# Seven PE-selected columns per chunk instead of eight, and PE selection steps paced by the Pool gathers

A Trainium2 kernel in raw Bass, reviewed for correctness before it was run.

## The reference

~~~python
import numpy as np
import jax
import jax.numpy as jnp
def _softmax(x, axis=-1):
    return jax.nn.softmax(x, axis=axis)
def _gelu(x):
    return jax.nn.gelu(x, approximate=True)
def _silu(x):
    return jax.nn.silu(x)
def _sigmoid(x):
    return jax.nn.sigmoid(x)
def _layernorm(x, axis=-1, eps=1e-05):
    m = jnp.mean(x, axis=axis, keepdims=True)
    v = jnp.var(x, axis=axis, keepdims=True)
    return (x - m) / jnp.sqrt(v + eps)
def _scatter_add(tgt, idx, src, axis=0):
    return tgt.at[idx].add(src)
def _segment_sum(src, seg, n):
    return jax.ops.segment_sum(src, seg, n)
kernel_name = 'mk_gnn_preln_d2_gnn_r8_315edd'
def setup_inputs(seed: int=0):
    np.random.seed(seed)
    _w = jnp.asarray
    def _rec_inputs():
        import jax
        import jax.numpy as jnp
        _gk = jax.random.key(seed)
        x = 0.0001712 + 1 * jax.random.normal(jax.random.fold_in(_gk, 1), (12500, 16), jnp.float32)
        _s = jax.random.randint(jax.random.fold_in(_gk, 2), (200000,), 0, 12500, jnp.int32)
        _d = jax.random.randint(jax.random.fold_in(_gk, 3), (200000,), 0, 12500, jnp.int32)
        _loop = jnp.arange(12500, dtype=jnp.int32)
        src = jnp.concatenate([_s, _d, _loop])
        dst = jnp.concatenate([_d, _s, _loop])
        _o = jnp.argsort(dst, stable=True)
        src = src[_o]
        dst = dst[_o]
        edge_attr_8 = 0.000714719 + 1.00021 * jax.random.normal(jax.random.fold_in(_gk, 12), (412500, 8), jnp.float32)
        edge_weight1 = jax.random.uniform(jax.random.fold_in(_gk, 14), (412500, 1), jnp.float32, 0.0, 1)
        return (x, src, dst, edge_attr_8, edge_weight1)
    x, src, dst, edge_attr_8, edge_weight1 = _rec_inputs()
    def _L0_gnn_setup():
        import jax, jax.numpy as jnp
        import numpy as np
        N_NODES = 6250
        N_EDGES = 50000
        D = 16
        E_FEAT = 8
        N_LAYERS = 3
        BN_EPS = 1e-05
        def _nnconv(x, src, dst, edge_attr, ew, eb, rw, rb):
            W = (edge_attr @ ew + eb).reshape(edge_attr.shape[0], x.shape[1], rw.shape[1])
            xj = x[src]
            msg = jnp.einsum('ei,eio->eo', xj, W)
            agg = jax.ops.segment_sum(msg, dst, num_segments=x.shape[0])
            return agg + x @ rw + rb
        def _batchnorm(x, gamma, beta):
            mean = jnp.mean(x, axis=0)
            var = jnp.mean(jnp.square(x - mean), axis=0)
            return (x - mean) * jax.lax.rsqrt(var + BN_EPS) * gamma + beta
        key = jax.random.key(seed)
        ks = jax.random.split(key, 12)
        x = jax.random.normal(ks[0], (N_NODES, D), dtype=jnp.float32)
        edge_index = jax.random.randint(ks[1], (2, N_EDGES), 0, N_NODES, dtype=jnp.int64)
        edge_attr = jax.random.normal(ks[2], (N_EDGES, E_FEAT), dtype=jnp.float32)
        s = 0.1
        edge_w = jax.random.normal(ks[3], (N_LAYERS, E_FEAT, D * D), dtype=jnp.float32) * s
        edge_b = jax.random.normal(ks[4], (N_LAYERS, D * D), dtype=jnp.float32) * s
        root_w = jax.random.normal(ks[5], (N_LAYERS, D, D), dtype=jnp.float32) * s
        root_b = jax.random.normal(ks[6], (N_LAYERS, D), dtype=jnp.float32) * s
        bn_gamma = jnp.ones((N_LAYERS - 1, D), dtype=jnp.float32)
        bn_beta = jnp.zeros((N_LAYERS - 1, D), dtype=jnp.float32)
        pred_w = jax.random.normal(ks[7], (D, D), dtype=jnp.float32) * s
        pred_b = jax.random.normal(ks[8], (D,), dtype=jnp.float32) * s
        return {'x': x, 'edge_index': edge_index, 'edge_attr': edge_attr, 'edge_w': edge_w, 'edge_b': edge_b, 'root_w': root_w, 'root_b': root_b, 'bn_gamma': bn_gamma, 'bn_beta': bn_beta, 'pred_w': pred_w, 'pred_b': pred_b}
    _L0_gnn_all = _L0_gnn_setup()
    _L0_gnn_in = {k: v for k, v in _L0_gnn_all.items() if k in ('edge_w', 'edge_b', 'root_w', 'root_b', 'bn_gamma', 'bn_beta', 'pred_w', 'pred_b')}
    del _L0_gnn_all
    def _L1_gnn_setup():
        import jax, jax.numpy as jnp
        import numpy as np
        N_NODES = 25000
        N_RAND_EDGES = 800000
        D = 16
        key = jax.random.key(seed)
        k1, k2, k3, k4, k5, k6 = jax.random.split(key, 6)
        inputs = jax.random.normal(k1, (N_NODES, D), dtype=jnp.float32)
        src_r = jax.random.randint(k2, (N_RAND_EDGES,), 0, N_NODES, dtype=jnp.int32)
        dst_r = jax.random.randint(k3, (N_RAND_EDGES,), 0, N_NODES, dtype=jnp.int32)
        loop = jnp.arange(N_NODES, dtype=jnp.int32)
        src = jnp.concatenate([src_r, loop])
        dst = jnp.concatenate([dst_r, loop])
        E = src.shape[0]
        timestamp = jax.random.uniform(k4, (E, 1), dtype=jnp.float32)
        W = jax.random.normal(k5, (D, D), dtype=jnp.float32) * (1.0 / np.sqrt(D))
        b = jax.random.normal(k6, (D,), dtype=jnp.float32) * 0.01
        return {'inputs': inputs, 'timestamp': timestamp, 'W': W, 'b': b, 'src': src, 'dst': dst}
    _L1_gnn_all = _L1_gnn_setup()
    _L1_gnn_in = {k: v for k, v in _L1_gnn_all.items() if k in ('W', 'b')}
    del _L1_gnn_all
    return {'x': x, 'src': src, 'dst': dst, 'edge_attr_8': edge_attr_8, 'edge_weight1': edge_weight1, 'L0_gnn_edge_w': _L0_gnn_in['edge_w'], 'L0_gnn_edge_b': _L0_gnn_in['edge_b'], 'L0_gnn_root_w': _L0_gnn_in['root_w'], 'L0_gnn_root_b': _L0_gnn_in['root_b'], 'L0_gnn_bn_gamma': _L0_gnn_in['bn_gamma'], 'L0_gnn_bn_beta': _L0_gnn_in['bn_beta'], 'L0_gnn_pred_w': _L0_gnn_in['pred_w'], 'L0_gnn_pred_b': _L0_gnn_in['pred_b'], 'L1_gnn_W': _L1_gnn_in['W'], 'L1_gnn_b': _L1_gnn_in['b']}
def reference(x, src, dst, edge_attr_8, edge_weight1, L0_gnn_edge_w, L0_gnn_edge_b, L0_gnn_root_w, L0_gnn_root_b, L0_gnn_bn_gamma, L0_gnn_bn_beta, L0_gnn_pred_w, L0_gnn_pred_b, L1_gnn_W, L1_gnn_b):
    import jax
    import jax.numpy as jnp
    def _L0_gnn_ref(x, edge_index, edge_attr, edge_w, edge_b, root_w, root_b, bn_gamma, bn_beta, pred_w, pred_b):
        import jax, jax.numpy as jnp
        import numpy as np
        N_NODES = 6250
        N_EDGES = 50000
        D = 16
        E_FEAT = 8
        N_LAYERS = 3
        BN_EPS = 1e-05
        def _nnconv(x, src, dst, edge_attr, ew, eb, rw, rb):
            W = (edge_attr @ ew + eb).reshape(edge_attr.shape[0], x.shape[1], rw.shape[1])
            xj = x[src]
            msg = jnp.einsum('ei,eio->eo', xj, W)
            agg = jax.ops.segment_sum(msg, dst, num_segments=x.shape[0])
            return agg + x @ rw + rb
        def _batchnorm(x, gamma, beta):
            mean = jnp.mean(x, axis=0)
            var = jnp.mean(jnp.square(x - mean), axis=0)
            return (x - mean) * jax.lax.rsqrt(var + BN_EPS) * gamma + beta
        src, dst = (edge_index[0], edge_index[1])
        h = x
        for i in range(N_LAYERS - 1):
            h = _nnconv(h, src, dst, edge_attr, edge_w[i], edge_b[i], root_w[i], root_b[i])
            h = _batchnorm(h, bn_gamma[i], bn_beta[i])
            h = jax.nn.relu(h)
        h = _nnconv(h, src, dst, edge_attr, edge_w[-1], edge_b[-1], root_w[-1], root_b[-1])
        h = jax.nn.relu(h)
        return h @ pred_w + pred_b
    def _L1_gnn_ref(inputs, timestamp, W, b, src, dst):
        import jax, jax.numpy as jnp
        import numpy as np
        N_NODES = 25000
        N_RAND_EDGES = 800000
        D = 16
        msg = inputs[src] * timestamp
        h = jax.ops.segment_max(msg, dst, num_segments=inputs.shape[0])
        return h @ W.T + b
    edge_index = jnp.stack([src, dst])
    h = jnp.maximum(_layernorm(x, axis=-1), 0.0)
    x = x + _L0_gnn_ref(h, edge_index, edge_attr_8, L0_gnn_edge_w, L0_gnn_edge_b, L0_gnn_root_w, L0_gnn_root_b, L0_gnn_bn_gamma, L0_gnn_bn_beta, L0_gnn_pred_w, L0_gnn_pred_b)
    h = jnp.maximum(_layernorm(x, axis=-1), 0.0)
    x = x + _L1_gnn_ref(h, edge_weight1, L1_gnn_W, L1_gnn_b, src, dst)
    return x
_drawn_inputs = setup_inputs
def setup_inputs(seed=0):
    import zlib
    import numpy as np
    out = dict(_drawn_inputs(seed))
    spreads = {'L0_gnn_bn_gamma': (1.0, 0.2), 'L0_gnn_bn_beta': (0.0, 0.1)}
    factors = {'L0_gnn_root_b': 7.875, 'L1_gnn_b': 8.0}
    for name, (base, spread) in spreads.items():
        noise = np.random.default_rng([zlib.crc32(name.encode()), seed]).standard_normal(out[name].shape)
        drawn = base * np.exp(spread * noise) if base else spread * noise
        out[name] = jnp.asarray(drawn.astype(out[name].dtype))
    for name, factor in factors.items():
        out[name] = (out[name] * factor).astype(out[name].dtype)
    return out
~~~

## The kernel before

This version passed the check below.

Parts that the change does not touch are left out, as marked.

~~~python
import numpy as np
import concourse.bass as bass
from concourse import mybir
from contextlib import ExitStack
F32, BF16, F16, I32 = mybir.dt.float32, mybir.dt.bfloat16, mybir.dt.float16, mybir.dt.int32
F32R = mybir.dt.float32r
ALU = mybir.AluOpType
ACT = mybir.ActivationFunctionType
AX = mybir.AxisListType
P = 128
N, D, EF, E, LAYERS = 12500, 16, 8, 412500, 3
FB = EF + 1
ROW = FB * D
NB = -(-N // P)
NPAD = NB * P
LAST = N - (NB - 1) * P
T = 26
CHUNKS = 124
STREAM = T * CHUNKS
EPAD = P * STREAM
SLOTS = 2
GB = 7
GROUPS = NB // GB
CW = ROW + D
PER_BANK = 512 // CW
TP = 8
TH = 5
HALVES = ((0, TH), (TH, TP))
TG = T - TP
ZONES = 4
NEAR = 25
BANKS = 4
HEAD = 4
W0, W1, W2 = 104, 64, 62
PE_EDGES = TP * P
FAR = 2.0 ** 90
BIG = 1.5e38
LN_EPS = BN_EPS = 1e-5
assert EPAD >= E and E > (P - 1) * STREAM and GROUPS * GB == NB and GROUPS % SLOTS == 0
assert CHUNKS % SLOTS == 0 and CHUNKS <= P and ZONES * NEAR >= NB and TH * D <= P
assert W0 * W1 * W2 == EPAD and STREAM % W2 == 0
class Count:
    def __init__(self, sem):
        self.sem, self.n = sem, 0
def build(nc, io):
    ctx = ExitStack()
    def sb(name, shape, dt=F32):
        return ctx.enter_context(nc.sbuf_tensor(name, shape, dt))
    def sem(name):
        return Count(ctx.enter_context(nc.semaphore(name)))
    def slots(make, name, *a):
        return [make(f"{name}{s}", *a) for s in range(SLOTS)]
    with ctx:
        conv_table = nc.dram_tensor("conv_table", (NPAD, ROW), F32, kind="Internal").ap()
        max_table = nc.dram_tensor("max_table", (NPAD, D), F32, kind="Internal").ap()
        scanned = nc.dram_tensor("scanned", (EPAD, D), F32, kind="Internal").ap()
        key_rows = nc.dram_tensor("key_rows", (CHUNKS, PE_EDGES), F16, kind="Internal").ap()
        near_rows = nc.dram_tensor("near_rows", (CHUNKS, PE_EDGES), F16, kind="Internal").ap()
# ... lines 59 to 98 left out
        G = slots(sb, "gathered", [P, T, ROW])
# ... lines 100 to 112 left out
        dst = G[1][:, :, :].rearrange("p t c -> p (t c)")[:, 0:STREAM].bitcast(I32)
        pe_src, pe_tmp = (t[0:CHUNKS, :, :].rearrange("p b d -> p (b d)")[:, 0:PE_EDGES].bitcast(I32)
                          for t in (agg, tmp))
        hs = slots(sb, "hs", [P, GB * D + 1])
        hT = slots(sb, "hT", [GB * D + 1, P])
        rows = slots(sb, "rows", [P, GB, ROW])
        pT = [ctx.enter_context(nc.psum_tensor(f"pT{s}", [P, 512], F32)) for s in range(SLOTS)]
        pY = [ctx.enter_context(nc.psum_tensor(f"pY{s}", [P, 3, 512], F32)) for s in range(SLOTS)]
        pE = pY[0]
        pG = [b[:, 0:NEAR * D] for b in (pY[0][:, 2, :], pY[1][:, 0, :], pY[1][:, 1, :], pY[1][:, 2, :])]
        s_first = sem("s_first")
        s_in = sem("s_in")
        s_w = sem("s_w")
        s_init = sem("s_init")
        s_free = slots(sem, "s_free")
        s_idx = slots(sem, "s_idx")
        s_run = slots(sem, "s_run")
        s_runfree = slots(sem, "s_runfree")
        s_step = sem("s_step")
        s_found = sem("s_found")
        s_hs = slots(sem, "s_hs")
        s_tr = slots(sem, "s_tr")
        s_hT = slots(sem, "s_hT")
        s_mm = slots(sem, "s_mm")
        s_rows = slots(sem, "s_rows")
        s_rowsfree = slots(sem, "s_rowsfree")
        s_keys = sem("s_keys")
        s_hotk = slots(sem, "s_hotk")
        s_gath = sem("s_gath")
        s_pick = sem("s_pick")
        s_xt = sem("s_xt")
        s_xeT = sem("s_xeT")
        s_prod = sem("s_prod")
        s_rowsG = sem("s_rowsG")
        s_abs = sem("s_abs")
        s_v = sem("s_v")
        s_p = sem("s_p")
        s_a = sem("s_a")
        s_tab = sem("s_tab")
        s_out = sem("s_out")
        tick = {e: sem(f"s_tick_{e}") for e in ("pool", "act", "dve", "pe", "sp")}
        programs = {e: [] for e in ("sync", "gpsimd", "scalar", "vector", "tensor")}
        def on(engine):
            return programs[engine].append
        def gate(eng, who, s, value):
            eng.wait_ge(s.sem, value)
            if who in ("pool", "act", "sp"):
                eng.sem_inc(tick[who].sem, 1)
        def bump(s, n=1):
            s.n += n
            return s.n
        first_loads = [(node_id, io["node_id"]), (row_first, io["row_first"]), (dst, io["dst"]), (x, io["x"]),
                       (ident, io["ident"]), (conv_w, io["conv_w"][0])]
        loads = [(pe_src, io["pe_src"]), (src, io["src"]), (lanes, io["lanes"]),
                 (real, io["real"]), (lin_w, io["lin_w"]), (gamma, io["gamma"]), (beta, io["beta"]),
                 (edge_i, io["borders"]), (zone_lane, io["zone_lane"]), (near_mask, io["near_mask"]),
                 (row_i, io["borders_row"]), (edge_w, io["edge_w"][0])]
        def sync_start(e):
            for lot, s in ((first_loads, s_first), (loads, s_in)):
                for tile, ap in lot:
                    e.dma_start(tile[tuple(slice(None) for _ in tile.shape)], ap).then_inc(s.sem, 16)
        on("sync")(sync_start)
        bump(s_in, 16 * len(loads))
        IN_ALL = s_in.n
        FIRST_ALL = bump(s_first, 16 * len(first_loads))
# ... lines 178 to 183 left out
        INIT_ALL = 2 + 2 * SLOTS
        zone_f = nears[0][0:CHUNKS, :]
        def vector_start(e):
            e.memset(ones[:, :], 1.0).then_inc(s_init.sem, 1)
            for s in range(SLOTS):
                e.memset(hs[s][:, :], 1.0).then_inc(s_init.sem, 1)
                e.memset(run[s][:, :, :], 0.0).then_inc(s_init.sem, 1)
                e.sem_inc(s_free[s].sem, 1)
                if TP < 2 * TH:
                    e.memset(xe[s][:, TP * D:], 0.0)
                e.memset(parts[s][:, NB:ZONES * NEAR, :].bitcast(F32), 0.0)
            e.memset(carry[:, D:D + 1], 1.0).then_inc(s_init.sem, 1)
# ... lines 196 to 200 left out
        def vector_masks(e):
# ... lines 202 to 224 left out
            step(e, e.tensor_scalar(pe_tmp, pe_tmp, 7, None, ALU.logical_shift_right))
            step(e, e.tensor_copy(keys[1][0:CHUNKS, :], pe_tmp))
            step(e, e.tensor_scalar(pe_src, pe_src, P - 1, None, ALU.bitwise_and))
            e.scalar_tensor_tensor(keys[0][0:CHUNKS, :], zone_f, float(P), pe_src, ALU.mult,
                                   ALU.add).then_inc(s_v.sem, 1)
        on("vector")(vector_start)
        on("vector")(vector_same)
        def masks_and_keys():
            on("vector")(vector_masks)
            v = bump(s_v)
            def sync_keys(e):
                e.wait_ge(s_v.sem, v)
                for ap, half in ((key_rows, keys[0]), (near_rows, keys[1])):
                    e.dma_start(ap, half[0:CHUNKS, :]).then_inc(s_keys.sem, 16)
                e.wait_ge(s_keys.sem, 32)
            on("sync")(sync_keys)
        def credits(name, engine, counts):
            def f(e):
                for c in counts:
                    e.sem_inc(c.sem, 1)
            on(engine)(f)
            for c in counts:
# ... lines 247 to 249 left out
        credits("sp", "sync", s_runfree + s_rowsfree)
        credits("pe", "tensor", s_tr + s_mm + [s_prod])
        credits("dve", "vector", [s_pick] * BANKS)
        s_pick.n = BANKS
# ... lines 254 to 260 left out
        def norm_relu():
            a0 = s_a.n
            bump(s_a)
            bump(s_v)
            v0 = s_v.n
            def vec(e):
# ... lines 267 to 283 left out
        def publish_h():
            bump(s_v)
            on("vector")(lambda e: e.memset(sink[:, :], 0.0).then_inc(s_v.sem, 1))
        def node_product(weights, width, out_fn, store, wait_weights=None):
            v_ready = s_v.n
            b = {k: [c.n for c in cs] for k, cs in
                 dict(hs=s_hs, tr=s_tr, hT=s_hT, mm=s_mm, rows=s_rows, rf=s_rowsfree).items()}
            per_bank = 512 // width if width * GB > 512 else GB
            pieces = [(k, min(per_bank, GB - k)) for k in range(0, GB, per_bank)]
            store_sems = slots(sem, f"s_store{len(programs['sync'])}_") if store else None
# ... lines 294 to 314 left out
            def pe_turn(e, i, s):
                gate(e, "pe", s_hs[s], i + (b["hs"][s] + 1))
                e.transpose(pT[s][0:GB * D + 1, 0:P], hs[s][:, :], ident[:, :]).then_inc(s_tr[s].sem, 1)
            def pe_pair(e, i, more):
                for s in range(SLOTS):
                    gate(e, "pe", s_hT[s], i + (b["hT"][s] + 1))
                    if more:
                        pe_turn(e, i + 1, s)
                    gate(e, "pe", s_rows[s], i + b["rows"][s])
                    for n, (k, m) in enumerate(pieces):
                        ins = e.matmul(pY[s][:, n, 0:m * width], hT[s][:, :],
                                       weights[:, k * width:(k + m) * width], start=True, stop=True)
                    ins.then_inc(s_mm[s].sem, 1)
            def pe(e):
                if wait_weights is not None:
                    e.wait_ge(wait_weights[0].sem, wait_weights[1])
# ... lines 331 to 334 left out
                pe_pair(e, it - 1, False)
            on("tensor")(pe)
            def vec(e):
                with e.Fori(0, GROUPS // SLOTS) as i:
                    for s in range(SLOTS):
                        gate(e, "dve", s_mm[s], i + b["mm"][s] + 1)
                        if store:
                            gate(e, "dve", s_rowsfree[s], i + b["rf"][s])
                        for n, (k, m) in enumerate(pieces):
                            ps = pY[s][:, n, 0:m * width].rearrange("p (b c) -> p b c", c=width)
                            ins = out_fn(e, s, ps, i * SLOTS + s, k, m)
                        ins.then_inc(s_rows[s].sem, 1)
            on("vector")(vec)
            if store:
                def sp(e):
                    with e.Fori(0, it) as i:
                        for s in range(SLOTS):
                            gate(e, "sp", s_rows[s], i + b["rows"][s] + 1)
                            e.dma_start(conv_rows[:, bass.ds((i * SLOTS + s) * GB, GB), :],
                                        rows[s][:, :, :]).then_inc(store_sems[s].sem, 16)
                        for s in range(SLOTS):
                            gate(e, "sp", store_sems[s], i * 16 + 16)
                            e.sem_inc(s_rowsfree[s].sem, 1)
                    e.sem_inc(s_tab.sem, 1)
                on("sync")(sp)
                bump(s_tab)
            for cs in (s_hs, s_tr, s_hT, s_mm, s_rows) + ((s_rowsfree,) if store else ()):
                for c in cs:
                    bump(c, it)
        def pool_gather(name, table, width, steps, iters, ready):
            got = slots(sem, f"s_got_{name}")
            b_idx = [c.n for c in s_idx]
            def pool(e):
                for c, v in ready:
                    e.wait_ge(c.sem, v)
                with e.Fori(0, iters) as i:
                    for s in range(SLOTS):
                        gate(e, "pool", s_idx[s], i + (b_idx[s] + 1))
                        for t in range(steps):
                            e.indirect_dma_start(
                                out=G[s][:, t, 0:width], out_offset=None, in_=table[:, :],
                                in_offset=bass.IndirectOffsetOnAxis(ap=idx[s][:, t:t + 1], axis=0)
                            ).then_inc(got[s].sem, 16)
            on("gpsimd")(pool)
            for c in s_free + s_idx:
                bump(c, iters)
            return got
        def node_gather(name, indices, indices_ready, table, width, ready, vec_group):
            b_free = [c.n for c in s_free]
            iters = GROUPS // SLOTS
            def act(e):
                e.wait_ge(s_v.sem, indices_ready)
                with e.Fori(0, iters) as i:
                    for s in range(SLOTS):
                        gate(e, "act", s_free[s], i + b_free[s])
                        e.copy(idx[s][:, 0:GB], indices[:, bass.ds((i * SLOTS + s) * GB, GB)]
                               ).then_inc(s_idx[s].sem, 1)
            on("scalar")(act)
            got = pool_gather(name, table, width, GB, iters, ready)
            def vec(e):
                with e.Fori(0, iters) as i:
                    for s in range(SLOTS):
                        gate(e, "dve", got[s], (i + 1) * (16 * GB))
                        vec_group(e, i, s)
            on("vector")(vec)
        def load_keys(e, keyed, n, s):
            for tile, ap, k in ((keys[s], key_rows, P), (nears[s], near_rows, P)):
                e.dma_start(tile[0:k, :], ap[bass.ds(n, 1), :].to_broadcast([k, PE_EDGES])
                            ).then_inc(keyed[s].sem, 16)
# ... lines 404 to 419 left out
                         bias=zone_lane[:, ZONES:ZONES + 1], scale=FAR).then_inc(s_hotk[s].sem, 1)
        def first_keys(name):
            keyed = slots(sem, f"s_keyed_{name}")
            b_hotk = [c.n for c in s_hotk]
            def sp(e):
                for s in range(SLOTS):
                    if b_hotk[s]:
                        e.wait_ge(s_hotk[s].sem, b_hotk[s])
                    load_keys(e, keyed, s, s)
                for s in range(SLOTS):
                    e.wait_ge(s_hotk[s].sem, b_hotk[s] + 1)
                    load_keys(e, keyed, SLOTS + s, s)
            on("sync")(sp)
            return keyed
        def first_hots(keyed):
            b_gath, b_abs = s_gath.n, s_abs.n
            def act(e):
                if b_gath:
                    e.wait_ge(s_gath.sem, b_gath)
                for s in range(SLOTS):
                    hots_begin(e, keyed, 0, s, b_abs)
                    hots_end(e, 0, s, b_abs)
            on("scalar")(act)
        def edges(name, table, width, attr_dram, attr_width, ready, is_max, v_parts, keyed):
            iters = CHUNKS // SLOTS
            first, last = (0, 0), (iters - 1, 1)
            b_free, b_run, b_rf, b_hotk = ([c.n for c in cs] for cs in (s_free, s_run, s_runfree, s_hotk))
            b_gath, b_pick, b_xt, b_xeT, b_prod, b_rg, b_abs = (
                c.n for c in (s_gath, s_pick, s_xt, s_xeT, s_prod, s_rowsG, s_abs))
            loaded = slots(sem, f"s_attr_{name}")
            stored = slots(sem, f"s_stored_{name}")
            def after(c):
                i, s = c
                return (i, 1) if s == 0 else (i + 1, 0)
            def number(c):
                return c[0] * SLOTS + c[1]
            def load_attr(e, c):
                i, s = c
                gate(e, "sp", s_free[s], i + b_free[s])
                e.dma_start(attr[s][:, :, 0:attr_width].rearrange("p t f -> p (t f)")
                            if attr_width == EF else attr1[s],
                            attr_dram[:, bass.ds(number(c) * T * attr_width, T * attr_width)]
                            ).then_inc(loaded[s].sem, 16)
            def run_stored(e, i, s):
                gate(e, "sp", stored[s], i * 16 + 16)
                e.sem_inc(s_runfree[s].sem, 1)
            def sp_body(e, c, more_keys, more_attr, before):
                i, s = c
                if more_keys:
                    gate(e, "sp", s_hotk[s], i + (b_hotk[s] + 2))
                    load_keys(e, keyed, number(c) + 2 * SLOTS, s)
                if more_attr:
                    load_attr(e, (i + 1, s))
                gate(e, "sp", s_run[s], i + b_run[s] + 1)
                e.dma_start(scanned_rows[:, bass.ds(number(c) * T * D, T * D)],
                            run[s][:, :, :].rearrange("p t d -> p (t d)")).then_inc(stored[s].sem, 16)
                if before is not None:
                    run_stored(e, *before)
            def sp(e):
# ... lines 479 to 481 left out
                sp_body(e, (0, 1), True, True, (0, 0))
                with e.Fori(1, iters - 2) as i:
                    sp_body(e, (i, 0), True, True, (i - 1, 1))
                    sp_body(e, (i, 1), True, True, (i, 0))
                sp_body(e, (iters - 2, 0), False, True, (iters - 3, 1))
                sp_body(e, (iters - 2, 1), False, True, (iters - 2, 0))
                sp_body(e, (iters - 1, 0), False, False, (iters - 2, 1))
                sp_body(e, (iters - 1, 1), False, False, (iters - 1, 0))
                run_stored(e, iters - 1, 1)
                e.sem_inc(s_tab.sem, 1)
            on("sync")(sp)
            bump(s_tab)
            def since_bank(j):
                if j >= BANKS:
                    return BANKS
                return TP + j - max(k for k in range(TP) if k % BANKS == j)
            def pe_step(e, c, j):
                i, s = c
                bank = j % BANKS
                gate(e, "pe", s_pick, number(c) * TP + (b_pick + j - since_bank(j) + 1))
                for z in range(ZONES):
                    for k, part in enumerate(parts):
                        e.matmul(pG[bank], hot_key[s][:, z, j * P:(j + 1) * P],
                                 part[:, z * NEAR:(z + 1) * NEAR, :], start=(z == 0 and k == 0), stop=False)
                e.matmul(pG[bank], not_near[s][:, j * P:(j + 1) * P], near_mask[:, :, :],
                         start=False, stop=True).then_inc(s_gath.sem, 1)
            def pe_turn(e, c, half):
                if is_max:
                    return
                a, b = HALVES[half]
                gate(e, "pe", s_pick, number(c) * TP + (b + b_pick))
                e.transpose(pT[0][0:TH * D, 0:P], xe[c[1]][:, a * D:(a + TH) * D], ident[:, :]
                            ).then_inc(s_xt.sem, 1)
            def pe_product(e, c, half):
                if is_max:
                    return
                gate(e, "pe", s_xeT, number(c) * 2 + (half + 1 + b_xeT))
                if not (c is first and half == 0 and b_rg == 0):
                    gate(e, "pe", s_rowsG, number(c) * 2 + (half + b_rg))
                for q, (k, m) in enumerate(pieces_of(half)):
                    ins = e.matmul(pE[:, q, 0:m * ROW], xeT[:, :], edge_w[:, k * ROW:(k + m) * ROW],
                                   start=True, stop=True)
                ins.then_inc(s_prod.sem, 1)
            def pe_hots(e, c):
                gate(e, "pe", s_hotk[c[1]], c[0] + (b_hotk[c[1]] + 1))
            def pe_body(e, c1, c2):
                for j in range(HEAD, HEAD + 2):
                    pe_step(e, c1, j)
                pe_turn(e, c1, 0)
                for j in range(HEAD + 2, TP - 1):
                    pe_step(e, c1, j)
                pe_product(e, c1, 0)
                pe_step(e, c1, TP - 1)
                if c2 is not None:
                    pe_hots(e, c2)
                    for j in range(2):
                        pe_step(e, c2, j)
                pe_turn(e, c1, 1)
                if c2 is not None:
                    for j in range(2, HEAD):
                        pe_step(e, c2, j)
                pe_product(e, c1, 1)
            rows_taken = [c.n for c in s_rows]
            def pe(e):
                e.wait_ge(s_v.sem, v_parts)
                for s in range(SLOTS):
                    e.wait_ge(s_rows[s].sem, rows_taken[s])
                pe_hots(e, first)
                for j in range(HEAD):
                    pe_step(e, first, j)
                pe_body(e, first, (0, 1))
                with e.Fori(0, iters - 1) as i:
                    pe_body(e, (i, 1), (i + 1, 0))
                    pe_body(e, (i + 1, 0), (i + 1, 1))
                pe_body(e, last, None)
            on("tensor")(pe)
            def act_turn(e, c, half):
                if is_max:
                    return
                gate(e, "act", s_xt, number(c) * 2 + (half + 1 + b_xt))
                gate(e, "act", s_prod, number(c) * 2 + (half + b_prod))
                e.copy(xeT[:, :], pT[0][0:TH * D, 0:P]).then_inc(s_xeT.sem, 1)
            def act_rows(e, c, half):
                if is_max:
                    return
                i, s = c
                gate(e, "act", s_free[s], i + b_free[s])
                gate(e, "act", s_prod, number(c) * 2 + (half + 1 + b_prod))
                at = TG + HALVES[half][0]
                for q, (k, m) in enumerate(pieces_of(half)):
                    ins = e.copy(G[s][:, at + k:at + k + m, :],
                                 pE[:, q, 0:m * ROW].rearrange("p (t c) -> p t c", c=ROW))
                ins.then_inc(s_rowsG.sem, 1)
            def act_body(e, c1, c2, c3):
                if c2 is not None:
                    hots_end(e, *c2, b_abs)
                act_turn(e, c1, 0)
                act_rows(e, c1, 0)
                if c3 is not None:
                    gate(e, "act", s_gath, number(c1) * TP + (TP + b_gath))
                    hots_begin(e, keyed, *c3, b_abs)
                act_turn(e, c1, 1)
                act_rows(e, c1, 1)
            def act(e):
                act_body(e, (0, 0), None, (1, 0))
                act_body(e, (0, 1), (1, 0), (1, 1))
                with e.Fori(1, iters - 1) as i:
                    act_body(e, (i, 0), (i, 1), (i + 1, 0))
                    act_body(e, (i, 1), (i + 1, 0), (i + 1, 1))
                act_body(e, (iters - 1, 0), last, None)
                act_body(e, last, None, None)
            on("scalar")(act)
            def pick(e, c, j):
                i, s = c
                gate(e, "dve", s_gath, number(c) * TP + (b_gath + j + 1))
                e.tensor_reduce(xe[s][:, j * D:(j + 1) * D], pG[j % BANKS].rearrange("p (r d) -> p d r", d=D),
                                AX.X, ALU.max).then_inc(s_pick.sem, 1)
            MARKS = 2 if is_max else 4
            base = [0]
            def body(e, c, c1, c2, got):
                i, s = c
                n = number(c)
                marks = [0]
                g = G[s]
# ... lines 606 to 611 left out
                def next_picks(*js):
                    for j in js:
                        if c1 is not None and j < TP:
                            pick(e, c1, j)
                def head_picks(*js):
                    for j in js:
# ... lines 618 to 622 left out
                def all_read():
                    e.sem_inc(s_free[s].sem, 1)
                next_picks(4, 5)
                gate(e, "dve", got[s], i * (16 * TG) + 16 * TG)
                gate(e, "dve", loaded[s], i * 16 + 16)
                if is_max:
                    by = attr1[s].unsqueeze(2).to_broadcast([P, T, D])
                    m_g = mark(tt(e, msg[:, 0:TG, :], g[:, 0:TG, 0:D], by[:, 0:TG, :], ALU.mult))
                    next_picks(6)
                    gate(e, "dve", s_pick, n * TP + (TP + b_pick))
                    m_p = mark(tt(e, msg[:, TG:T, :], xe[s][:, 0:TP * D].rearrange("p (t d) -> p t d", d=D),
                                  by[:, TG:T, :], ALU.mult))
                    need(m_g)
                    pool_columns_read()
# ... lines 637 to 640 left out
                else:
# ... lines 642 to 645 left out
                    def total(a, b):
                        return mark(e.tensor_reduce(
                            msg[:, a:b, :].rearrange("p t d -> p (t d)"),
                            g[:, a:b, :].rearrange("p t (d f) -> p (t d) f", f=FB), AX.X, ALU.add))
                    m_g = product(0, TG)
                    next_picks(6)
                    gate(e, "dve", s_rowsG, n * 2 + (2 + b_rg))
                    m_p = product(TG, T)
                    next_picks(7)
                    need(m_g)
                    m_tg = total(0, TG)
                    next_picks(8)
                    need(m_tg)
                    pool_columns_read()
                    need(m_p)
                    m_tp = total(TG, T)
                    next_picks(9)
                    need(m_tp)
                    all_read()
                head_picks(0)
                gate(e, "dve", s_runfree[s], i + b_rf[s])
                flags = same[:, bass.ds(n * T, T)]
                for d in range(D):
                    ins = e.tensor_tensor_scan(run[s][:, :, d], flags, msg[:, :, d],
                                               run[1 - s][:, T - 1, d:d + 1],
                                               ALU.add if is_max else ALU.mult,
                                               ALU.max if is_max else ALU.add)
                    if d == D - 1:
                        ins.then_inc(s_run[s].sem, 1)
                    if d % 8 == 7:
                        head_picks(1 + d // 8)
                head_picks(3)
                gate(e, "dve", s_run[s], i + (b_run[s] + 1))
                assert marks[0] == MARKS
            got = pool_gather(name, table, width, TG, iters, ready)
            def indices(e, c):
                i, s = c
                return e.tensor_scalar(idx[s][:, 0:TG], src[:, bass.ds(number(c) * T, TG)],
                                       0.0, None, ALU.add).then_inc(s_idx[s].sem, 1)
            def vec(e):
                base[0] = s_step.n
                for s in range(SLOTS):
                    e.wait_ge(s_free[s].sem, b_free[s])
                    indices(e, (0, s))
                for j in range(TP):
                    pick(e, (0, 0), j)
                for j in range(HEAD):
                    pick(e, (0, 1), j)
                with e.Fori(0, iters - 1) as i:
                    body(e, (i, 0), (i, 1), (i + 1, 0), got)
                    body(e, (i, 1), (i + 1, 0), (i + 1, 1), got)
                body(e, (iters - 1, 0), last, None, got)
                body(e, last, None, None, got)
                s_step.n += MARKS * CHUNKS
            on("vector")(vec)
            for cc in s_run + s_runfree + s_hotk:
                bump(cc, iters)
            bump(s_abs, CHUNKS * ZONES * 2)
            for cc in (s_gath, s_pick):
                bump(cc, CHUNKS * TP)
            if not is_max:
                for cc in (s_xt, s_xeT, s_prod, s_rowsG):
                    bump(cc, 2 * CHUNKS)
        def pieces_of(half):
            m = HALVES[half][1] - HALVES[half][0]
            return [(k, min(3, m - k)) for k in range(0, m, 3)]
        def parts_of_h():
            v = bump(s_v)
            def vec(e):
                step(e, e.tensor_copy(parts[0][:, 0:NB, :], h[:, :, :]))
                step(e, tt(e, tmp[:, :, :], h[:, :, :], parts[0][:, 0:NB, :].bitcast(F32), ALU.subtract))
                e.tensor_copy(parts[1][:, 0:NB, :], tmp[:, :, :]).then_inc(s_v.sem, 1)
            on("vector")(vec)
            return v
        attr1 = [a[:, :, :].rearrange("p t f -> p (t f)")[:, 0:T] for a in attr]
        def hand_over_vec():
            v = bump(s_v)
            on("vector")(lambda e: e.memset(sink[:, :], 0.0).then_inc(s_v.sem, 1))
            return v
        def last_of(e, level, width):
            r = rank[:, level, :]
            step(e, e.tensor_scalar(r, r, -1.0, 0.0, ALU.add, ALU.max))
            if level:
                step(e, e.scalar_tensor_tensor(r, rank[:, level - 1, :], float(width), r, ALU.mult, ALU.add))
        def compare(e, entries, blocks, nodes_of, out, room=0):
            shape = [P, blocks, entries.shape[2]]
            hit = carry_hi[:, :, :].rearrange("p b d -> p (b d)")[:, room:room + blocks * shape[2]].rearrange(
                "p (b w) -> p b w", b=blocks)
            ins = tt(e, hit, entries, nodes_of.unsqueeze(2).to_broadcast(shape), ALU.is_le)
            return ins, lambda: e.tensor_reduce(out, hit, AX.X, ALU.add)
        HALF = NB // 2
        found = [k[:, :, :].rearrange("p t c -> p (t c)").bitcast(I32)[:, 0:HALF * W1] for k in G]
        def look_up_start():
            v = bump(s_v)
            per = NB // GROUPS * 2
            def vec(e):
# ... lines 742 to 758 left out
        def look_up_pieces():
            v = bump(s_v)
            def vec(e):
                e.wait_ge(s_found.sem, 16 * NB)
# ... lines 763 to 773 left out
        def look_up_edges(pieces_ready):
# ... lines 775 to 783 left out
            node_gather("look", rank_i, pieces_ready,
                        io["dst"].rearrange("p (k w) -> (p k) w", w=W2).bitcast(F32), W2, [], chunk)
            v = bump(s_v)
            def vec(e):
                step(e, e.memset(sink[:, :], 0.0))
# ... lines 789 to 792 left out
        def nodes(name, is_max, ends_ready):
            run_last = run[(CHUNKS - 1) % SLOTS]
            run_v = s_run[(CHUNKS - 1) % SLOTS].n
            tab = s_tab.n
            p0, v0 = s_p.n, s_v.n
            bump(s_p, 3)
            bump(s_v, 3)
            def vec_carry(e):
                e.wait_ge(s_run[(CHUNKS - 1) % SLOTS].sem, run_v)
                e.tensor_copy(state[:, :], run_last[:, T - 1, :]).then_inc(s_v.sem, 1)
                e.wait_ge(s_p.sem, p0 + 1)
# ... lines 804 to 820 left out
            rows_b = [c.n for c in s_rows]
            def pe(e):
                e.wait_ge(s_v.sem, v0 + 1)
                e.transpose(pT[0][0:D, 0:P], state[:, :], ident[:, :]).then_inc(s_p.sem, 1)
# ... lines 825 to 834 left out
                e.matmul(pY[0][:, 2, 0:NB], head_lo[:, :], head_hi[:, :], start=True, stop=True
                         ).then_inc(s_p.sem, 1)
            on("tensor")(pe)
            def chunk(e, i, s):
                flat = agg[:, :, :].rearrange("p b d -> p (b d)")
# ... lines 840 to 863 left out
        def batch_norm(layer):
            p0, v0, a0 = s_p.n, s_v.n, s_a.n
            bump(s_p, 2)
            bump(s_v, 3)
            bump(s_a)
            per_feature = "p b d -> p d b"
            def pads_to_zero(e, t):
# ... lines 871 to 894 left out
            on("vector")(vec)
            def pe(e):
                for k in range(2):
                    e.wait_ge(s_v.sem, v0 + 1 + k)
                    e.matmul(pT[0][:, 0:D], ones[:, :], bn[:, 0, :], start=True, stop=True
                             ).then_inc(s_p.sem, 1)
            on("tensor")(pe)
            def act(e):
                e.wait_ge(s_v.sem, v0 + 3)
# ... lines 904 to 909 left out
        for layer in range(LAYERS):
            if layer:
# ... lines 912 to 917 left out
                on("sync")(load_w)
                bump(s_w, 32)
            def conv_out(e, s, ps, g, k, m):
                e.tensor_copy(rows[s][:, k:k + m, :], ps[:, :, 0:ROW])
# ... lines 922 to 993 left out
def kernel(**inputs):
    import concourse.bacc as _bacc
    from concourse.bass_utils import run_bass_kernel_spmd as _run
    def streams(a, fill):
# ... lines 998 to 1000 left out
        return out.reshape(P, -1)
    def diagonal(n, blocks, width, bias):
        out = np.zeros((n * D + 1, n * width), np.float32)
        for b in range(n):
            out[b * D:(b + 1) * D, b * width:(b + 1) * width] = blocks
            out[n * D, b * width:(b + 1) * width] = bias
        return out
    f = {k: np.asarray(v) for k, v in inputs.items()}
# ... lines 1009 to 1027 left out
    arrays = {
# ... lines 1029 to 1038 left out
        "near_mask": -np.eye(P, NEAR, dtype=np.float32).astype(mybir.dt.np(BF16))[:, :, None].repeat(D, 2),
        "pe_src": streams(f["src"], 0).reshape(P, CHUNKS, T)[:, :, TG:].transpose(1, 2, 0).reshape(
            CHUNKS, PE_EDGES),
        "lanes": np.broadcast_to(order.astype(np.float32), (P, P)),
        "real": (order < LAST).astype(np.float32)[:, None],
# ... lines 1044 to 1051 left out
    io = {k[3:]: nc.dram_tensor(k, v.shape, mybir.dt.from_np(v.dtype), kind="ExternalInput").ap()
          for k, v in arrays.items()}
    io["out"] = nc.dram_tensor("out", (P, NB, D), F32, kind="ExternalOutput").ap()
    build(nc, io)
    got = _run(nc, [arrays], core_ids=[0]).results[0]["out"]
    return np.asarray(got).transpose(1, 0, 2).reshape(NPAD, D)[:N]
~~~

## The change

The change moves one more of each chunk's 26 edge columns from the TensorE one-hot selection to the Pool gathers, so TP becomes 7 and TG becomes 19. It also spreads the TensorE selection steps over the time Pool spends issuing a chunk's gathers. Pool raises a new semaphore, `s_pace`, at seven evenly spaced gathers per chunk, and TensorE waits for one of these raises before each selection step. The first four steps of an edge phase run without pacing.

~~~diff
--- before.py
+++ after.py
@@ -22,9 +22,9 @@
 GB = 7
 GROUPS = NB // GB
 CW = ROW + D
 PER_BANK = 512 // CW
-TP = 8
+TP = 7
 TH = 5
 HALVES = ((0, TH), (TH, TP))
 TG = T - TP
 ZONES = 4
@@ -144,8 +144,9 @@
         s_xeT = sem("s_xeT")
         s_prod = sem("s_prod")
         s_rowsG = sem("s_rowsG")
         s_abs = sem("s_abs")
+        s_pace = sem("s_pace")
         s_v = sem("s_v")
         s_p = sem("s_p")
         s_a = sem("s_a")
         s_tab = sem("s_tab")
@@ -360,9 +361,9 @@
                 bump(s_tab)
             for cs in (s_hs, s_tr, s_hT, s_mm, s_rows) + ((s_rowsfree,) if store else ()):
                 for c in cs:
                     bump(c, it)
-        def pool_gather(name, table, width, steps, iters, ready):
+        def pool_gather(name, table, width, steps, iters, ready, paces=()):
             got = slots(sem, f"s_got_{name}")
             b_idx = [c.n for c in s_idx]
             def pool(e):
                 for c, v in ready:
@@ -370,8 +371,10 @@
                 with e.Fori(0, iters) as i:
                     for s in range(SLOTS):
                         gate(e, "pool", s_idx[s], i + (b_idx[s] + 1))
                         for t in range(steps):
+                            if t in paces:
+                                e.sem_inc(s_pace.sem, 1)
                             e.indirect_dma_start(
                                 out=G[s][:, t, 0:width], out_offset=None, in_=table[:, :],
                                 in_offset=bass.IndirectOffsetOnAxis(ap=idx[s][:, t:t + 1], axis=0)
                             ).then_inc(got[s].sem, 16)
@@ -445,8 +448,9 @@
             first, last = (0, 0), (iters - 1, 1)
             b_free, b_run, b_rf, b_hotk = ([c.n for c in cs] for cs in (s_free, s_run, s_runfree, s_hotk))
             b_gath, b_pick, b_xt, b_xeT, b_prod, b_rg, b_abs = (
                 c.n for c in (s_gath, s_pick, s_xt, s_xeT, s_prod, s_rowsG, s_abs))
+            b_pace = s_pace.n
             loaded = slots(sem, f"s_attr_{name}")
             stored = slots(sem, f"s_stored_{name}")
             def after(c):
                 i, s = c
@@ -523,23 +527,30 @@
                                    start=True, stop=True)
                 ins.then_inc(s_prod.sem, 1)
             def pe_hots(e, c):
                 gate(e, "pe", s_hotk[c[1]], c[0] + (b_hotk[c[1]] + 1))
+            def pe_pace(e, c, k):
+                gate(e, "pe", s_pace, number(c) * TP + (b_pace + k + 1))
             def pe_body(e, c1, c2):
                 for j in range(HEAD, HEAD + 2):
+                    pe_pace(e, c1, j - HEAD)
                     pe_step(e, c1, j)
                 pe_turn(e, c1, 0)
                 for j in range(HEAD + 2, TP - 1):
+                    pe_pace(e, c1, j - HEAD)
                     pe_step(e, c1, j)
                 pe_product(e, c1, 0)
+                pe_pace(e, c1, TP - 1 - HEAD)
                 pe_step(e, c1, TP - 1)
                 if c2 is not None:
                     pe_hots(e, c2)
                     for j in range(2):
+                        pe_pace(e, c1, TP - HEAD + j)
                         pe_step(e, c2, j)
                 pe_turn(e, c1, 1)
                 if c2 is not None:
                     for j in range(2, HEAD):
+                        pe_pace(e, c1, TP - HEAD + j)
                         pe_step(e, c2, j)
                 pe_product(e, c1, 1)
             rows_taken = [c.n for c in s_rows]
             def pe(e):
@@ -676,9 +687,9 @@
                         head_picks(1 + d // 8)
                 head_picks(3)
                 gate(e, "dve", s_run[s], i + (b_run[s] + 1))
                 assert marks[0] == MARKS
-            got = pool_gather(name, table, width, TG, iters, ready)
+            got = pool_gather(name, table, width, TG, iters, ready, [k * TG // TP for k in range(TP)])
             def indices(e, c):
                 i, s = c
                 return e.tensor_scalar(idx[s][:, 0:TG], src[:, bass.ds(number(c) * T, TG)],
                                        0.0, None, ALU.add).then_inc(s_idx[s].sem, 1)
@@ -700,8 +711,9 @@
             on("vector")(vec)
             for cc in s_run + s_runfree + s_hotk:
                 bump(cc, iters)
             bump(s_abs, CHUNKS * ZONES * 2)
+            bump(s_pace, CHUNKS * TP)
             for cc in (s_gath, s_pick):
                 bump(cc, CHUNKS * TP)
             if not is_max:
                 for cc in (s_xt, s_xeT, s_prod, s_rowsG):
~~~

## The check

The check is the build for the chip, then a run in the instruction-level simulator with its race detector on. The run must end, and the outputs must be finite and agree with the reference within bounds. The ways it can end:

A. it passes
B. a data race: two accesses to the same memory (SBUF, PSUM or DRAM) that nothing orders, a PSUM bank conflict among them
C. a semaphore race: a wait that different increments can meet, or an increment or clear that is not ordered with a wait and can change what the wait sees
D. deadlock or hang: instructions wait on each other for ever, whether the build finds the cycle, the simulator stops, or the run times out
E. NaN or inf turns up in an output or on the way
F. wrong values: finite, but they differ from the reference by more than the check allows
G. a read of memory that was never written or still holds another tile's data, or an access out of bounds
H. the build refuses the kernel: no space, an operand or instruction that the hardware rules do not allow, or a check of the builder such as low-precision accumulation
I. the chip stops the program with an error

## The review, before the run

**Pace counts.** `[k * TG // TP for k in range(TP)]` gives 0, 2, 5, 8, 10, 13, 16. These are seven distinct values below 19, so Pool raises `s_pace` exactly 7 times per chunk, matching `bump(s_pace, CHUNKS * TP)` (868 per phase). In `pe_body` the waits use k = 0, 1 (j = 4, 5), k = 2 (j = 6) and k = 3..6 (next chunk's j = 0..3). No k exceeds 6. `range(HEAD + 2, TP - 1)` is empty at TP = 7, but step 6 is still issued by `pe_step(e, c1, TP - 1)`. The last chunk leaves k = 3..6 unawaited, and the next phase's `b_pace` counts them. Only Pool raises the semaphore, in program order, and nothing clears it. `node_gather` leaves `paces` empty.

**Deadlock, the place deserving the least trust.** TensorE now depends on Pool, Pool on `s_idx`, and `s_idx` on VectorE, which waits for TensorE.
- DVE `body` for chunk n begins with picks (n+1, 4) and (n+1, 5), which need paces of chunk n+1.
- Pool's chunk n+1 needs indices taken to be written by `pool_columns_read()` in body n-1 (its definition is not shown). The first two chunks get theirs from `indices(e, (0, s))` before any pick.
- Head picks (n+2, 0..3) need paces k = 3..6 of chunk n+1, which the same indices release.
- Step (n+1, 6) now follows `pe_product(n+1, 0)`. That needs pick (n+1, 4), ACT's `hots_end(n+2)` and `act_rows(n, 1)`. None of these waits for the rest of body n.
- ACT's wait for all seven steps of chunk n comes after `act_rows(n, 0)`, whose product precedes step 6.
- Pool's `ready` waits now also hold back steps 4 onward of the first chunk. The visible table store is an earlier block on every engine (`s_tab` raised by `node_product`).

No cycle closes.

**PSUM gather banks.** TP is no longer a multiple of BANKS, so bank use is 0,1,2,3,0,1,2. `since_bank` gives 3, 3, 3, 7 for j = 0..3, and 4 afterwards. Step (n+1, 0) waits for 7n+5 picks, which includes (n, 4), the last reader of bank 0. Steps 1 and 2 wait for 7n+6 and 7n+7. Step 3 waits for 7n+4, which covers (n, 3), the last user of bank 3. With the four credits, the first chunk asks for 2, 3, 4 and 1. Across phases the same offsets land on the previous last readers. DVE picks stay in strict j order; `next_picks(7)` to `(9)` vanish through `j < TP`.

**Product banks, pT and xeT.** `pieces_of` gives (0,3),(3,2) and then (0,2). `pE` therefore uses banks 0 and 1, while `pG[0]` is bank 2. The second half is 288 columns. The handshakes on `s_xt`, `s_xeT`, `s_prod` and `s_rowsG` keep two per chunk.

**xe.** The second transpose reads columns 80:160. Real data ends at 112, and `e.memset(xe[s][:, TP * D:], 0.0)` fills the rest. A pick for n+2 follows `s_gath`, issued after both transposes of chunk n on PE.

**G.** Pool writes columns 0..18, while ACT writes 19..23 and 24..25. Together they cover all 26. DVE waits for 304 increments per chunk and slot. The total is 18848, against 17856 before.

**Shapes.** PE_EDGES is 896, and host `pe_src`, `key_rows` and the 1568-wide `agg` and `tmp` views all follow. `src[..., TG]`, `msg[:, TG:T, :]` and `by[:, TG:T, :]` agree.

**DVE hazards.** With fewer picks between arithmetic steps, explicit `need(...)` waits still order the reads of the products and totals, and in the conv phases `marks` still counts 4.

**Build.** There is one more semaphore. A register times 7 already occurs with GB. Extra PE waits use the existing `gate` form. Hidden tile declarations could alias something sized for TP = 8, which cannot be closed from the shown lines.

**Numerics.** Only the split between gathered and selected columns moves; both paths carried edges before.

Chances: A 0.87, B 0.03, C 0.01, D 0.04, E 0.005, F 0.015, G 0.01, H 0.015, I 0.005.

Forecast: A

## The result

The version passed the check. It also gave the right result on a Trainium2 chip.

## An earlier try

An earlier version of this change failed with a semaphore race:

~~~text
SemaphoreRace: PE (I-5907) waits for semaphore $154 s_got_conv00 >= 16, which can be met by Pool (I-1195) (incremented it to 16) and also by Pool (I-1237) (incremented it to 240): on hardware the wait may pass after either.
~~~

From that version to this one:

~~~diff
--- before.py
+++ after.py
@@ -139,18 +139,19 @@
         s_keys = sem("s_keys")
         s_hotk = slots(sem, "s_hotk")
         s_gath = sem("s_gath")
         s_pick = sem("s_pick")
         s_xt = sem("s_xt")
         s_xeT = sem("s_xeT")
         s_prod = sem("s_prod")
         s_rowsG = sem("s_rowsG")
         s_abs = sem("s_abs")
+        s_pace = sem("s_pace")
         s_v = sem("s_v")
         s_p = sem("s_p")
         s_a = sem("s_a")
         s_tab = sem("s_tab")
         s_out = sem("s_out")
         tick = {e: sem(f"s_tick_{e}") for e in ("pool", "act", "dve", "pe", "sp")}
         programs = {e: [] for e in ("sync", "gpsimd", "scalar", "vector", "tensor")}
         def on(engine):
             return programs[engine].append
@@ -355,28 +356,30 @@
                         for s in range(SLOTS):
                             gate(e, "sp", store_sems[s], i * 16 + 16)
                             e.sem_inc(s_rowsfree[s].sem, 1)
                     e.sem_inc(s_tab.sem, 1)
                 on("sync")(sp)
                 bump(s_tab)
             for cs in (s_hs, s_tr, s_hT, s_mm, s_rows) + ((s_rowsfree,) if store else ()):
                 for c in cs:
                     bump(c, it)
-        def pool_gather(name, table, width, steps, iters, ready):
+        def pool_gather(name, table, width, steps, iters, ready, paces=()):
             got = slots(sem, f"s_got_{name}")
             b_idx = [c.n for c in s_idx]
             def pool(e):
                 for c, v in ready:
                     e.wait_ge(c.sem, v)
                 with e.Fori(0, iters) as i:
                     for s in range(SLOTS):
                         gate(e, "pool", s_idx[s], i + (b_idx[s] + 1))
                         for t in range(steps):
+                            if t in paces:
+                                e.sem_inc(s_pace.sem, 1)
                             e.indirect_dma_start(
                                 out=G[s][:, t, 0:width], out_offset=None, in_=table[:, :],
                                 in_offset=bass.IndirectOffsetOnAxis(ap=idx[s][:, t:t + 1], axis=0)
                             ).then_inc(got[s].sem, 16)
             on("gpsimd")(pool)
             for c in s_free + s_idx:
                 bump(c, iters)
             return got
         def node_gather(name, indices, indices_ready, table, width, ready, vec_group):
@@ -440,18 +443,19 @@
                     hots_begin(e, keyed, 0, s, b_abs)
                     hots_end(e, 0, s, b_abs)
             on("scalar")(act)
         def edges(name, table, width, attr_dram, attr_width, ready, is_max, v_parts, keyed):
             iters = CHUNKS // SLOTS
             first, last = (0, 0), (iters - 1, 1)
             b_free, b_run, b_rf, b_hotk = ([c.n for c in cs] for cs in (s_free, s_run, s_runfree, s_hotk))
             b_gath, b_pick, b_xt, b_xeT, b_prod, b_rg, b_abs = (
                 c.n for c in (s_gath, s_pick, s_xt, s_xeT, s_prod, s_rowsG, s_abs))
+            b_pace = s_pace.n
             loaded = slots(sem, f"s_attr_{name}")
             stored = slots(sem, f"s_stored_{name}")
             def after(c):
                 i, s = c
                 return (i, 1) if s == 0 else (i + 1, 0)
             def number(c):
                 return c[0] * SLOTS + c[1]
             def load_attr(e, c):
                 i, s = c
@@ -519,20 +523,19 @@
                 if not (c is first and half == 0 and b_rg == 0):
                     gate(e, "pe", s_rowsG, number(c) * 2 + (half + b_rg))
                 for q, (k, m) in enumerate(pieces_of(half)):
                     ins = e.matmul(pE[:, q, 0:m * ROW], xeT[:, :], edge_w[:, k * ROW:(k + m) * ROW],
                                    start=True, stop=True)
                 ins.then_inc(s_prod.sem, 1)
             def pe_hots(e, c):
                 gate(e, "pe", s_hotk[c[1]], c[0] + (b_hotk[c[1]] + 1))
             def pe_pace(e, c, k):
-                gathers = max(1, k * TG // TP)
-                gate(e, "pe", got[c[1]], c[0] * (16 * TG) + 16 * gathers)
+                gate(e, "pe", s_pace, number(c) * TP + (b_pace + k + 1))
             def pe_body(e, c1, c2):
                 for j in range(HEAD, HEAD + 2):
                     pe_pace(e, c1, j - HEAD)
                     pe_step(e, c1, j)
                 pe_turn(e, c1, 0)
                 for j in range(HEAD + 2, TP - 1):
                     pe_pace(e, c1, j - HEAD)
                     pe_step(e, c1, j)
                 pe_product(e, c1, 0)
@@ -679,19 +682,19 @@
                                                ALU.add if is_max else ALU.mult,
                                                ALU.max if is_max else ALU.add)
                     if d == D - 1:
                         ins.then_inc(s_run[s].sem, 1)
                     if d % 8 == 7:
                         head_picks(1 + d // 8)
                 head_picks(3)
                 gate(e, "dve", s_run[s], i + (b_run[s] + 1))
                 assert marks[0] == MARKS
-            got = pool_gather(name, table, width, TG, iters, ready)
+            got = pool_gather(name, table, width, TG, iters, ready, [k * TG // TP for k in range(TP)])
             def indices(e, c):
                 i, s = c
                 return e.tensor_scalar(idx[s][:, 0:TG], src[:, bass.ds(number(c) * T, TG)],
                                        0.0, None, ALU.add).then_inc(s_idx[s].sem, 1)
             def vec(e):
                 base[0] = s_step.n
                 for s in range(SLOTS):
                     e.wait_ge(s_free[s].sem, b_free[s])
                     indices(e, (0, s))
@@ -703,18 +706,19 @@
                     body(e, (i, 0), (i, 1), (i + 1, 0), got)
                     body(e, (i, 1), (i + 1, 0), (i + 1, 1), got)
                 body(e, (iters - 1, 0), last, None, got)
                 body(e, last, None, None, got)
                 s_step.n += MARKS * CHUNKS
             on("vector")(vec)
             for cc in s_run + s_runfree + s_hotk:
                 bump(cc, iters)
             bump(s_abs, CHUNKS * ZONES * 2)
+            bump(s_pace, CHUNKS * TP)
             for cc in (s_gath, s_pick):
                 bump(cc, CHUNKS * TP)
             if not is_max:
                 for cc in (s_xt, s_xeT, s_prod, s_rowsG):
                     bump(cc, 2 * CHUNKS)
         def pieces_of(half):
             m = HALVES[half][1] - HALVES[half][0]
             return [(k, min(3, m - k)) for k in range(0, m, 3)]
         def parts_of_h():
~~~

## Which parts matter

Each of these was run through the same check:

- the change without its part at lines 26 to 26 (from `TP = 8`) of the kernel before: passed the check

## Why

**What the runs show.** The version passed and gave the right result on a Trainium2 chip. An earlier try failed, and on the lines printed the two differ in how the pace is signalled. With the line at `TP = 8` kept, the rest of the change also passed. `TP = 7` without pacing was not run.

**Pace semaphore.** The earlier try waited in `pe_pace` on `got`, the semaphore that each gather raises by 16 on completion. The tool reported a PE wait for `s_got_conv00 >= 16` that Pool's I-1195 or I-1237 could meet. The Trainium skill's DMA page ("DMA: Bandwidth & Descriptors") explains why: transfers in flight finish in any order, so a partial count on a shared semaphore does not say which one landed. VectorE's wait on the same semaphore is sound because `gate(e, "dve", got[s], i * (16 * TG) + 16 * TG)` asks for the full chunk total, provided the slot's next gathers are issued only after that wait, which the index writes appear to ensure.

Now `e.sem_inc(s_pace.sem, 1)` runs on Pool's instruction stream before the chosen gather. It has one raiser, in program order, so each value comes from one increment. It says only that Pool reached that gather. That is enough, because no data rests on it: TensorE's steps read `hot_key`, `not_near`, `parts` and `near_mask`, not the `G` that the gathers write, and the version before ordered these steps without `s_pace`.

**Pace counts.** At `TP = 7`, TG is 19 and the raises fall at gathers 0, 2, 5, 8, 10, 13 and 16. That is seven per chunk and 868 over 124 chunks, as `bump(s_pace, CHUNKS * TP)` records. The waits use k = 0 to 6. At `TP = 8`, TG is 18 and the raises fall at 0, 2, 4, 6, 9, 11, 13 and 15, for k = 0 to 7. Two equal entries in the list would leave one raise short and hang TensorE (not run).

**Deadlock.** In TensorE's order, steps 4 to 6 of chunk n+1 and then steps 0 to 3 of chunk n+2 wait for Pool's chunk n+1. Pool waits there for that chunk's indices. `vec` writes the indices of chunks 0 and 1 before any pick. Later ones appear to be written around `pool_columns_read()`, whose definition is left out. That call stands after body n's picks of chunk n+1 and before its head picks of chunk n+2. On that reading TensorE never waits for indices that need its own later step, and the passing run agrees.

**PSUM banks.** Seven steps over four banks no longer divide evenly. `return TP + j - max(k for k in range(TP) if k % BANKS == j)` gives 3, 3, 3 and 7 for steps 0 to 3. Step 0 of chunk n therefore waits until five picks of chunk n-1 are done, including pick 4, the last reader of bank 0. A constant distance of BANKS would have waited for four. In the max phase, where `pe_turn` returns at once and so does not wait for the fifth pick, TensorE could then write bank 0 while VectorE might still read it (not run).

**Columns and padding.** Pool fills columns 0 to 18 of `G`. Where `is_max` is false, ACT fills 19 to 23 and 24 to 25 through `at = TG + HALVES[half][0]`. The second transpose reads columns 80 to 159 of `xe`, and picks fill only up to 111. `e.memset(xe[s][:, TP * D:], 0.0)` covers the rest. Without it the transpose would read bytes that were never written (not run).

**Not settled.** No timing is shown, so whether pacing or the smaller TP helps is open. The hidden lines were exercised only by the runs.

## On a chip

The chip run shown gave the right result, so values are not left open for that run; how gathers and TensorE overlap in time, and whether pacing pays, are not shown. The DMA page of the Trainium skill says completions on one queue need not be in order, and in the code shown no wait on a partial gather count remains.

## The review in hindsight

The forecast was right. The step that decided the new semaphore was "Only Pool raises the semaphore, in program order, and nothing clears it", together with the count of seven raises against waits k = 0 to 6. The earlier try on `got` lacked that order: its raises came from several gathers, which complete independently.

The bank arithmetic ("`since_bank` gives 3, 3, 3, 7 for j = 0..3") closed the riskiest effect of the new TP. The trace of index writes against picks closed the new dependency of TensorE on Pool, with `pool_columns_read()` rightly marked as not shown.

One gap remains. The review did not say why a raise made before a gather is issued, and so no sign that any gather landed, is acceptable. The lines of `pe_step` show it: its matmuls read `hot_key`, `parts`, `not_near` and `near_mask`, never `G`.

## What to carry to other kernels

When one engine is paced by another's DMAs, do not wait on a partial count of a completion semaphore shared by transfers in flight. Wait for the full total, and check that later transfers on that semaphore are issued only after that wait or after the counted transfers have been waited for; or raise a separate semaphore from the issuing engine in program order, and then, unless that engine has waited for the transfers before the raise, check that no data rests on that semaphore. When a step count stops being a multiple of the bank count, recompute for each step which earlier reader last used its bank.
